# A change to a kernel

A Trainium2 kernel in raw Bass. Each change is traced through the code before it is run; then its result is given, and at the end why.

## The inputs

From the reference program:

~~~python
kernel_name = 'mk_flamingo_gated_d1_seqx_r4_95a286'
~~~

The reference program's inputs, by name, type and shape:

~~~text
x: float32 [8, 512, 256]
ctx_1024: float32 [8, 512, 256]
g_xattn: float32 [1]
g_ffn: float32 [1]
L0_xattn_Wq: float32 [256, 256]
L0_xattn_bq: float32 [256]
L0_xattn_Wk: float32 [256, 256]
L0_xattn_bk: float32 [256]
L0_xattn_Wv: float32 [256, 256]
L0_xattn_bv: float32 [256]
L0_xattn_Wo: float32 [256, 256]
L0_xattn_bo: float32 [256]
L0_ffn_clip_x: float32 [1]
L0_ffn_clip_down: float32 [1]
L0_ffn_w_gate: float32 [704, 256]
L0_ffn_w_up: float32 [704, 256]
L0_ffn_w_down: float32 [256, 704]
~~~

## The kernel

This version passes the check below. Parts that the changes do not touch are left out, as marked.

~~~python
from contextlib import ExitStack
import numpy as np
import concourse.bass as bass
from concourse import mybir
F32 = mybir.dt.float32
BF16 = mybir.dt.bfloat16
I16 = mybir.dt.int16
ALU = mybir.AluOpType
ACT = mybir.ActivationFunctionType
AX = mybir.AxisListType
B, S, D = 8, 512, 256
H, HD = 16, 16
INNER = 704
P = 128
NT = B * S // P
TPB = S // P
KC = D // P
HPU = 4
UPB = H // HPU
NU = B * UPB
TERMS_Q = (0, 0, 0, 1, 1, 2)
TERMS_K = (0, 1, 2, 0, 1, 0)
NTERM = len(TERMS_Q)
ROWS = NTERM * HD
MROWS = 2
COLS = 32
EPS = 1e-5
# ... lines 28 to 36 left out
DMA = 16
def over_batches(eng, body, count, peel_last, peel_first=1):
    for b in range(peel_first):
        body(b)
    with eng.Fori(peel_first, count - 1 if peel_last else count) as b:
        body(b)
    if peel_last:
        body(count - 1)
def wait_if(eng, sem, value):
    if not isinstance(value, int) or value > 0:
        eng.wait_ge(sem, value)
def is_first(b):
    return isinstance(b, int) and b == 0
def beyond_second(b):
    return not isinstance(b, int) or b >= 2
def is_last(b):
    return isinstance(b, int) and b == B - 1
def build(nc, a, scratch, out_dram):
    top = ExitStack()
    with top:
        def sb(stack, name, shape, dt=F32):
            return stack.enter_context(nc.sbuf_tensor(name, shape, dt))
        def ps(stack, name, shape, dt=F32):
            return stack.enter_context(nc.psum_tensor(name, shape, dt))
        def sem(name):
            return top.enter_context(nc.semaphore(name))
        X = sb(top, "X", [P, NT, D])
        V = sb(top, "V", [P, NT, D])
# ... lines 65 to 71 left out
        ident = sb(top, "ident", [P, P])
# ... lines 73 to 92 left out
        LN_CONST = (-1.0 / D, 1.0 / D, EPS, -0.5, -1.0)
        ln_const = sb(top, "ln_const", [P, len(LN_CONST), TPB])
        ln_tmp = [sb(top, f"ln_tmp{i}", [P, TPB]) for i in range(2)]
        ln_const_ready = sem("ln_const_ready")
# ... lines 97 to 103 left out
        def x1_means(pool, b):
            cols = bass.ds(TPB * b, TPB)
            pool.wait_ge(x1_summed, TPB * (b + 1))
            nc.gpsimd.tensor_tensor(negmean1[:, cols], x1_sum[:, cols], ln_const[:, 0, :], ALU.mult).then_inc(x1_centred, 1)
            nc.gpsimd.tensor_tensor(mean[:, cols], x1_sum[:, cols], ln_const[:, 1, :], ALU.mult).then_inc(x1_centred, 1)
        def x1_scale(pool, b, var, done):
            nc.gpsimd.tensor_tensor(ln_tmp[1][:], var, ln_const[:, 2, :], ALU.add).then_inc(ln_step, 1)
            pool.wait_ge(ln_step, done + 1)
            nc.gpsimd.tensor_tensor(rstd[:, bass.ds(TPB * b, TPB)], ln_tmp[1][:], ln_const[:, 3, :], ALU.pow).then_inc(x1_scaled, 1)
        def x1_variance(pool, b):
            pool.wait_ge(x1_squared, TPB * (b + 1))
            wait_if(pool, x1_scaled, b)
            nc.gpsimd.tensor_tensor(ln_tmp[0][:], x1_square[:, bass.ds(TPB * b, TPB)], ln_const[:, 1, :], ALU.mult).then_inc(ln_step, 1)
# ... lines 117 to 124 left out
        q6 = [sb(mid, f"q6_{g}", [ROWS + MROWS, HPU, S], BF16) for g in range(UPB)]
        k6 = [sb(mid, f"k6_{g}", [ROWS + MROWS, HPU, S], BF16) for g in range(UPB)]
        parts = sb(mid, "parts", [P, 4, 3, S], BF16)
        unit_in = [sem(f"unit_in{g}") for g in range(UPB)]
        NLOAD = 2 * NTERM * DMA
        def load_unit(sp, b, g, which=(0, 1)):
            both = ((k6[g], TERMS_K, 2), (q6[g], TERMS_Q, 0))
            for dst, terms, c0 in (both[w] for w in which):
                for t, n in enumerate(terms):
                    src = scratch[n, c0 + g // 2, (g % 2) * 64:(g % 2) * 64 + 64, bass.ds(b * S, S)]
                    sp.dma_start(dst[t * HD:(t + 1) * HD, :, :], src.rearrange("(h d) t -> d h t", d=HD)).then_inc(unit_in[g], DMA)
        work = sb(mid, "work", [P, 4, 2, S])
        bias = sb(mid, "bias", [P, 4])
        cs = sb(mid, "cs", [P, 2, S])
        stA = ExitStack()
        wq = sb(stA, "wq", [P, KC, D])
        wk = sb(stA, "wk", [P, KC, D])
        wv = sb(stA, "wv", [P, KC, D])
# ... lines 143 to 150 stand in the diff
        shift = sb(stA, "shift", [P, TPB])
        psA = ExitStack()
        xT_ps = ps(psA, "xT_ps", [P, KC, S])
        q_ps = ps(psA, "q_ps", [P, 2, S])
        v_ps = ps(psA, "v_ps", [P, TPB, D])
        k_ps = ps(psA, "k_ps", [P, 2, S])
        bias_in = sem("bias_in")
        x0_in = sem("x0_in")
        x1_in = sem("x1_in")
        x2_in = sem("x2_in")
        x_in = sem("x_in")
        k_in = sem("k_in")
        v_in = sem("v_in")
        q_in = sem("q_in")
        gate_in = sem("gate_in")
        late_in = sem("late_in")
        const_ready = sem("const_ready")
# ... lines 168 to 171 left out
        x_stats_ready = sem("x_stats_ready")
        moments_ready = sem("moments_ready")
        x_spread_step = sem("x_spread_step")
        shift_ready = sem("shift_ready")
        xn_ready = sem("xn_ready")
        xT_ready = sem("xT_ready")
        xnT_ready = sem("xnT_ready")
        v_ready = sem("v_ready")
        v_kept = sem("v_kept")
# ... lines 181 to 188 left out
        NSTORE = 3 * DMA
        def rope(dve, b, i):
            h = i % 2
            dve.wait_ge(qk_ready, 2 * b + i // 2 + 1)
            if not is_first(b):
# ... lines 194 to 196 left out
            nc.vector.scalar_tensor_tensor(work[:, i, 0, :], src[:, h, :], bias[:, i:i + 1], cs[:, 0, :], ALU.add, ALU.mult)
            o = i + 1 - 2 * h
            nc.vector.scalar_tensor_tensor(work[:, i, 1, :], src[:, 1 - h, :], bias[:, o:o + 1], cs[:, 1, :], ALU.add, ALU.mult).then_inc(rot_ready, 1)
        def rope_sum(eng, ns, b, i):
            eng.wait_ge(rot_ready, 4 * b + i + 1)
            ns.tensor_tensor(work[:, i, 0, :], work[:, i, 0, :], work[:, i, 1, :], ALU.add if i % 2 else ALU.subtract)\
# ... lines 203 to 210 left out
        def hi_part(act, b, i):
            wait_roped(act, b, i)
            if not is_first(b):
                act.wait_ge(stored[i], NSTORE * b)
            nc.scalar.activation(parts[:, i, 0, :], top_half(work[:, i, 0, :]), ACT.Copy)
# ... lines 216 to 218 left out
        def mid_part(act, b, i):
            act.wait_ge(r1_ready, 4 * b + i + 1)
            nc.scalar.activation(parts[:, i, 1, :], top_half(work[:, i, 1, :]), ACT.Copy).then_inc(mid_ready, 1)
        def lo_part(pool, b, i):
            pool.wait_ge(r1_ready, 4 * b + i + 1)
            if not is_first(b):
# ... lines 225 to 227 left out
        def store(sp, b, i):
            sp.wait_ge(mid_ready, 4 * b + i + 1)
            sp.wait_ge(lo_ready, 4 * b + i + 1)
            for n in range(3):
                sp.dma_start(scr_rows[n, 1 - i // 2, i % 2, :, :, bass.ds(b * S, S)], parts[:, i, n, :]).then_inc(stored[i], DMA)
        CONSTS = 5
        with nc.Block() as block:
            @block.sync
            def _(sp):
                ctx_v = a["ctxT"].rearrange("(c p) t -> p c t", p=P)
                x_v = a["x"].rearrange("(t p) d -> p t d", p=P)
                def load_x(b, arrived):
                    tiles = bass.ds(TPB * b, TPB)
                    sp.dma_start(X[:, tiles, :], x_v[:, tiles, :]).then_inc(arrived, DMA)
                def load_ctx(b):
                    if b >= 2:
                        sp.wait_ge(v_ready, 2 * (b - 1))
                    sp.dma_start(ctx[b % 2][:], ctx_v[:, :, b * S:(b + 1) * S]).then_inc(ctx_in[b % 2], DMA)
# ... lines 246 to 257 left out
                def load_late(lo, hi):
                    for dst, src in late[lo:hi]:
                        sp.dma_start(dst, src).then_inc(late_in, DMA)
                UNITS = {3: (0, 0), 4: (0, 1), 5: (1, 0), 6: (1, 1)}
                def body(b):
                    for i in range(3):
                        store(sp, b - 1, i)
                    if b + 2 < B:
                        load_ctx(b + 2)
                    store(sp, b - 1, 3)
                    if b > 1:
                        load_late(4 * (b - 2), 4 * (b - 1))
                    if b == 3:
                        for i in range(4):
                            sp.wait_ge(stored[i], NSTORE)
                    if b in UNITS:
                        load_unit(sp, 0, UNITS[b][0], (UNITS[b][1],))
                sp.dma_start(wk[:], a["wkT"].rearrange("(c p) n -> p c n", p=P)).then_inc(k_in, DMA)
                load_ctx(0)
                load_x(0, x0_in)
                sp.dma_start(bias[:], a["bkq"]).then_inc(bias_in, DMA)
                sp.dma_start(cs[:], a["rope"]).then_inc(bias_in, DMA)
                sp.dma_start(wv[:], a["wvT"].rearrange("(c p) n -> p c n", p=P)).then_inc(v_in, DMA)
                sp.dma_start(wq[:], a["wqT"].rearrange("(c p) n -> p c n", p=P)).then_inc(q_in, DMA)
                load_x(1, x1_in)
                sp.dma_start(gates[:], a["gates"].partition_broadcast(P)).then_inc(gate_in, DMA)
                load_ctx(1)
                load_x(2, x2_in)
                for b in range(3, B):
                    load_x(b, x_in)
                load_ctx(2)
                for b in range(1, B):
                    body(b)
            @block.tensor
            def _(pe):
                def body(pair, odd):
                    b = 2 * pair + odd
                    pe.wait_ge(ctx_in[odd], DMA * (pair + 1))
                    if is_first(b):
                        pe.wait_ge(k_in, DMA)
                    else:
                        pe.wait_ge(rot_ready, 4 * (b - 1) + 2)
                    for m in range(2):
# ... lines 301 to 324 stand in the diff
                        pe.wait_ge(rot_ready, 4 * (b - 1) + 4)
                    for m in range(2):
                        for c in range(KC):
                            if m == 0:
                                pe.wait_ge(xnT_ready, KC * b + c + 1)
                            last = nc.tensor.matmul(q_ps[:, m, :], wq[:, c, m * P:(m + 1) * P], xnT[:, c, :], start=(c == 0), stop=(c == KC - 1))
                    last.then_inc(qk_ready, 1)
                for odd in range(2):
                    body(0, odd)
                with pe.Fori(1, B // 2) as pair:
                    for odd in range(2):
                        body(pair, odd)
            @block.scalar
            def _(act):
                def normalise(b):
                    act.wait_ge(shift_ready, b + 1)
                    wait_if(act, xT_ready, KC * b)
                    for t in range(TPB):
# ... lines 343 to 349 stand in the diff
                        for i in (2, 3):
                            hi_part(act, b - 1, i)
                    for c in range(KC):
                        act.wait_ge(xT_ready, KC * b + c + 1)
                        if c == 0:
                            wait_if(act, qk_ready, 2 * b)
                        nc.scalar.activation(xnT[:, c, :], xT_ps[:, c, :], ACT.Copy).then_inc(xnT_ready, 1)
# ... lines 357 to 365 stand in the diff
                        normalise(b + 1)
                normalise(0)
                over_batches(act, body, B, True, 2)
                act.wait_ge(gate_in, DMA)
                nc.scalar.activation(tanhg[:], gates[:, 0:2], ACT.Tanh).then_inc(tanh_ready, 1)
                nc.scalar.activation(clipe[:], gates[:, 2:4], ACT.Exp, scale=-1.0).then_inc(tanh_ready, 1)
# ... lines 372 to 415 stand in the diff
            def _(pool):
                def scale_and_shift(b):
# ... lines 418 to 425 stand in the diff
                    nc.gpsimd.tensor_tensor(shift[:], negmean[:], x_rstd[:], ALU.mult).then_inc(shift_ready, 1)
                def body(b):
                    if not is_first(b):
                        lo_part(pool, b - 1, 0)
                        rope_sum(pool, nc.gpsimd, b - 1, 2)
                        for i in (1, 2, 3):
                            lo_part(pool, b - 1, i)
                    for i in (0, 1):
                        rope_sum(pool, nc.gpsimd, b, i)
                    if not is_last(b):
                        scale_and_shift(b + 1)
                for i, value in enumerate(LN_CONST):
                    nc.gpsimd.memset(ln_const[:, i, :], value).then_inc(ln_const_ready, 1)
                for m, value in ((ident, 0.0), (identb, 0.0), (onesf, 1.0)):
                    nc.gpsimd.memset(m[:], value).then_inc(const_ready, 1)
                pool.wait_ge(const_ready, 3)
# ... lines 442 to 455 stand in the diff
        stB = ExitStack()
        prob = [sb(stB, f"prob{i}", [P, HPU, S]) for i in range(2)]
        v_u = [sb(stB, f"v_u{i}", [P, TPB, HPU, 32]) for i in range(2)]
        negm = [sb(stB, f"negm{i}", [P, HPU * TPB]) for i in range(2)]
        msplit = [sb(stB, f"msplit{i}", [P, 2, HPU * TPB], BF16) for i in range(2)]
        mrow = [sb(stB, f"mrow{i}", [2 * HPU * TPB, P], BF16) for i in range(2)]
        turned = sb(stB, "turned", [P, QB, 32])
        recip = sb(stB, "recip", [P, QB])
        normal = [sb(stB, f"normal{c}", [P, QB, 32]) for c in range(KC)]
        attnT = [sb(stB, f"attnT{c}", [P, S]) for c in range(KC)]
        diag = sb(stB, "diag", [P, KC, P])
        unused = [sb(stB, f"unused{i}", [P, D], BF16) for i in range(2)]
        table_out = sb(stB, "table_out", [P, 1])
        psB = ExitStack()
        mx_ps = [ps(psB, f"mx_ps{i}", [P, 2, S]) for i in range(2)]
        pv_ps = ps(psB, "pv_ps", [P, S])
        st_ps = [ps(psB, f"st_ps{i}", [P, S]) for i in range(3)]
        mrow_in = [sem(f"mrow_in{g}") for g in range(UPB)]
# ... lines 474 to 510 left out
        def wait_score_bank(eng, b, g, i):
            n = 16 * (UPB * b + g)
            if slot(i) == TURN_SLOT + 3 and not (is_last(b) and g == 3):
                eng.wait_ge(mrow_ready, UPB * b + g + 2)
            elif i < 3:
                if not (is_first(b) and g == 0):
# ... lines 517 to 528 left out
        def is_tail(b):
            return isinstance(b, int) and b == B
        with nc.Block() as block:
            @block.sync
            def _(sp):
                def max_rows(n, g):
                    sp.wait_ge(mrow_ready, n + 1)
                    for i in range(MROWS):
                        sp.dma_start(q6[g][ROWS + i:ROWS + i + 1, :, :].rearrange("o h (t p) -> o (h t) p", p=P),
                                     mrow[g % 2][i * HPU * TPB:(i + 1) * HPU * TPB, :]).then_inc(mrow_in[g], DMA)
                def body(b):
                    for g in range(UPB):
                        u = UPB * b + g
                        nb, ng = (b + 1, g - 1) if g else (b, 3)
                        if not (is_last(b) and g):
                            if not (is_first(b) and g == 0):
                                sp.wait_ge(st_ready, 16 * u)
                            load_unit(sp, nb, ng)
                        if not (is_last(b) and g == 3):
                            max_rows(u + 1, (g + 1) % UPB)
# ... lines 549 to 554 left out
                over_batches(sp, body, B, True)
            @block.tensor
            def _(pe):
                def scores(b, g, kt, h):
                    i = HPU * kt + h
                    wait_score_bank(pe, b, g, i)
                    for lo in range(0, P, COLS):
                        last = nc.tensor.matmul(score_bank(i)[lo:lo + COLS, :], k6[g][:, h, kt * P + lo:kt * P + lo + COLS], q6[g][:, h, :],
                                                start=True, stop=True)
                    last.then_inc(st_ready, 1)
                def query_scores(b, g, h, j, pair):
                    for qt in (2 * j, 2 * j + 1):
                        for lo in range(0, P, COLS):
                            last = nc.tensor.matmul(pair[lo:lo + COLS, qt % 2, :], q6[g][0:ROWS, h, qt * P + lo:qt * P + lo + COLS], k6[g][0:ROWS, h, :],
                                                    start=True, stop=True)
                    last.then_inc(mx_ready, 1)
                def ahead_scores(b, g, kt, j):
                    mb, mg = (b, g + 2) if g < 2 else (b + 1, g - 2)
                    n = 8 * (UPB * mb + mg) + 2 * kt + j
                    if g in (1, 2) and kt == 2 and j == 1:
                        if not is_first(b):
# ... lines 576 to 579 left out
                def weigh(b, g, kt):
                    u = UPB * b + g
                    pe.wait_ge(exp_done, 16 * u + HPU * (kt + 1))
                    if kt == 0:
                        pe.wait_ge(v_unit, u + 1)
                        if not (is_first(b) and g == 0):
# ... lines 586 to 590 left out
                def max_transpose(b, g):
                    u = UPB * b + g
# ... lines 593 to 612 left out
                def project(b, hf):
# ... lines 614 to 617 left out
                    elif is_last(b) and hf == 1:
                        pe.wait_ge(mx_read, 8 * NU)
                    else:
                        pe.wait_ge(mx_read, 8 * (UPB * b + hf + 3) + 3)
# ... lines 622 to 628 left out
                def body(b):
                    for g in range(UPB):
                        u = UPB * b + g
                        mb, mg = (b, g + 2) if g < 2 else (b + 1, g - 2)
                        ahead = not (is_last(b) and g >= 2)
                        if ahead:
                            pe.wait_ge(unit_in[mg], NLOAD * (mb + 1))
                        pe.wait_ge(mrow_in[g], MROWS * DMA * (b + 1))
                        for kt in range(TPB):
                            for h in range(HPU):
                                scores(b, g, kt, h)
                                if ahead and h in (0, 2):
                                    ahead_scores(b, g, kt, h // 2)
                            if kt:
                                weigh(b, g, kt - 1)
                            elif not (is_first(b) and g == 0):
                                weigh(*((b, g - 1) if g else (b - 1, 3)), 3)
                            if is_last(b) and g >= 2 and 4 * (g - 2) + kt < NWT:
                                weight_transpose(4 * (g - 2) + kt)
                            if is_last(b) and g == 3 and kt == 1:
                                down_scales()
                            if kt == 0 and not (is_last(b) and g == 3):
                                max_transpose(b, g)
                            if not is_first(b):
                                if kt == 1 and g in (1, 2):
                                    project(b, g - 1)
# ... lines 655 to 670 left out
                over_batches(pe, body, B, True)
# ... lines 672 to 675 left out
            def _(act):
                def exps(b, g, kt, hs):
                    s = TPB * (UPB * b + g) + kt
                    for h in hs:
                        act.wait_ge(st_ready, HPU * s + h + 1)
                        if h == 0 and not (is_first(b) and g == 0 and kt < 2):
                            act.wait_ge(pv_done, s - 1)
                        nc.scalar.activation(prob[kt % 2][:, h, :], score_bank(HPU * kt + h)[:], ACT.Exp, scale=SCALE).then_inc(exp_done, 1)
                def take_max(b, g):
                    act.wait_ge(maxT_ready, UPB * b + g + 2)
                    nc.scalar.activation(mrow[(g + 1) % 2][:], turn_bank, ACT.Copy).then_inc(mrow_ready, 1)
                def x1_total(b, t):
                    act.wait_ge(x1_ready, 2 * b + t // 2 + 1)
                    T = bass.ds(TPB * b + t, 1)
                    nc.scalar.activation(unused[t % 2][:], X[:, T, :].rearrange("p o d -> p (o d)"), ACT.Copy, accum_out=x1_sum[:, T]).then_inc(x1_summed, 1)
                def x1_spread(b, t):
                    act.wait_ge(x1_centred, 2 * b + 2)
                    T = bass.ds(TPB * b + t, 1)
                    nc.scalar.activation(unused[t % 2][:], X[:, T, :].rearrange("p o d -> p (o d)"), ACT.Square, bias=negmean1[:, T],
                                         accum_out=x1_square[:, T]).then_inc(x1_squared, 1)
                def body(b):
                    for g in range(UPB):
                        for kt in range(TPB):
                            exps(b, g, kt, (0, 1))
                            if not is_first(b):
                                if g in (1, 2) and kt == 3:
                                    x1_total(b - 1, 2 * (g - 1))
                                if g in (2, 3) and kt == 0:
                                    x1_total(b - 1, 2 * (g - 2) + 1)
                                if g == 3 and kt > 1:
                                    x1_spread(b - 1, kt - 2)
                            if beyond_second(b) and g == 0 and kt < 2:
                                x1_spread(b - 2, kt + 2)
                            exps(b, g, kt, (2, 3))
                            if kt == 0 and not (is_last(b) and g == 3):
                                take_max(b, g)
# ... lines 712 to 728 left out
            def _(dve):
                def maxima(b, g, h, j, pair):
                    dve.wait_ge(mx_ready, 8 * (UPB * b + g) + 2 * h + j + 1)
                    lo = h * TPB + 2 * j
                    nc.vector.tensor_reduce(negm[g % 2][:, lo:lo + 2], pair[:], op=ALU.max, axis=AX.X, negate=True).then_inc(mx_read, 1)
                def turn_out(b, g):
                    u = UPB * b + g
                    dve.wait_ge(pv_done, TPB * u)
                    if not (is_first(b) and g == 1):
                        dve.wait_ge(normal_ready, u - 1)
                    nc.vector.transpose(turned[:].rearrange("p k e -> p (k e)"), pv_ps[:]).then_inc(outT_ready, 1)
                def invert_sums(b, g):
                    u = UPB * b + g
                    dve.wait_ge(outT_ready, u)
                    nc.vector.reciprocal(recip[:], turned[:, :, HD]).then_inc(recip_ready, 1)
                def turn_back(b, c):
                    dve.wait_ge(normal_ready, UPB * b + 2 * c + 2)
                    if not is_first(b):
                        dve.wait_ge(wo_ready, 2 * b)
                    nc.vector.transpose(attnT[c][:], normal[c][:].rearrange("p k e -> p (k e)")).then_inc(attnT_ready, 1)
                def residual(b, hf):
                    dve.wait_ge(wo_ready, 2 * (b - 1) + hf + 1)
                    dve.wait_ge(xb_ready, b)
                    xt = X[:, bass.ds(TPB * (b - 1) + 2 * hf, 2), :]
                    src = project_bank(b, hf)
                    nc.vector.tensor_tensor(xt, src.rearrange("p (t d) -> p t d", t=2), xt, ALU.add).then_inc(x1_ready, 1)
                def x1_statistics(hf):
                    dve.wait_ge(x1_ready, 2 * (B - 1) + hf + 1)
                    for t in (2 * hf, 2 * hf + 1):
                        nc.vector.bn_stats(stats[:, t, :], X[:, TPB * (B - 1) + t, :]).then_inc(tail_stats, 1)
                def x1_normalise(b, centre):
                    dve.wait_ge(x1_scaled, b + 1)
                    for t in range(TPB):
                        T = TPB * b + t
                        nc.vector.tensor_scalar(V[:, T, :], X[:, T, :], centre(t), rstd[:, T:T + 1], ALU.subtract, ALU.mult).then_inc(xn_done, 1)
# ... lines 764 to 766 left out
                def body(b):
                    for g in range(UPB):
                        mb, mg = (b, g + 2) if g < 2 else (b + 1, g - 2)
                        ahead = not (is_last(b) and g >= 2)
                        for kt in range(TPB):
                            if kt == 1 and not (is_first(b) and g == 0):
                                turn_out(b, g)
                            if kt == 2 and g in (1, 2) and not is_first(b):
                                residual(b, g - 1)
                            if ahead:
                                maxima(mb, mg, kt, 0, pair_bank(g, kt, 0))
                            if kt == 1 and not (is_first(b) and g == 0):
                                invert_sums(b, g)
                            if ahead:
                                maxima(mb, mg, kt, 1, pair_bank(g, kt, 1))
                            if kt == 3 and g == 0 and not is_first(b):
                                turn_back(b - 1, 1)
                            if kt == 3 and g == 2:
                                turn_back(b, 0)
                            if is_last(b) and g >= 2 and TPB * (g - 2) + kt < B - 2:
                                x1_largest(TPB * (g - 2) + kt)
                            if is_first(b):
                                weight_maxima(TPB * g + kt)
                            if is_last(b) and g >= 2 and 4 * (g - 2) + kt < NWT:
                                keep_weights(4 * (g - 2) + kt)
                            if is_last(b) and g == 3 and kt == 1:
                                dve.wait_ge(ds_ready, 1)
                                nc.vector.tensor_scalar(dscale[:], ds_ps, tanhg[:, 1:2], None, ALU.mult).then_inc(ds_read, 1)
                pieces = [(wgT[:].rearrange("p c (i q) -> p (c i) q", q=P), 0, 12), (wuT[:].rearrange("p c (i q) -> p (c i) q", q=P), 12, 24),
                          (wdT[:].rearrange("p i (c q) -> p (i c) q", q=P), 24, 36)]
                def weight_maxima(n):
                    if n == 0:
                        dve.wait_ge(late_in, 11 * DMA)
                    if n < 12:
                        nc.vector.tensor_reduce(wmax[:, n:n + 1], wf[:, n, :], op=ALU.max, axis=AX.X, apply_absolute_value=True).then_inc(w_step, 1)
# ... lines 802 to 805 left out
                    elif n == 14:
# ... lines 807 to 811 left out
                        nc.vector.tensor_scalar(clips[:], clipe[:], 1.0, QMAX, ALU.add, ALU.mult).then_inc(clip_step, 1)
# ... lines 813 to 830 left out
                nc.vector.tensor_tensor(bo_b[:], wobv_ps, bo_raw[:], ALU.add).then_inc(bo_ready, 1)
# ... lines 832 to 835 left out
                nc.vector.tensor_scalar(bo_b[:], bo_b[:], tanhg[:, 0:1], None, ALU.mult).then_inc(bo_ready, 1)
# ... lines 837 to 856 left out
            def _(pool):
                pool.wait_ge(late_in, 11 * DMA)
                for c in range(KC):
                    nc.gpsimd.tensor_tensor(bv_rep[:, c, :], onesf[:], bv_col[:, c:c + 1].broadcast_to([P, P]), ALU.mult).then_inc(bv_ready, 1)
# ... lines 861 to 872 left out
                def split_max(b, g):
# ... lines 874 to 877 left out
                    nc.gpsimd.tensor_tensor(msplit[g % 2][:, 0, :], negm[g % 2][:], onesf[:, 0:HPU * TPB], ALU.mult).then_inc(msplit_step, 1)
# ... lines 879 to 886 left out
                def normalise(b, g):
# ... lines 888 to 893 left out
                    nc.gpsimd.tensor_tensor(normal[c][:, :, j * HD:(j + 1) * HD], turned[:, :, 0:HD],
                                            recip[:].unsqueeze(2).broadcast_to([P, QB, HD]), ALU.mult).then_inc(normal_ready, 1)
                def prepare_weights(g):
                    if g == 0:
                        nc.gpsimd.tensor_tensor(woT[:], wo_raw[:], tanhg[:, 0:1].unsqueeze(2).broadcast_to([P, KC, D]), ALU.mult).then_inc(woT_ready, 1)
# ... lines 899 to 902 left out
                    if g == 2:
                        for c in range(KC):
                            nc.gpsimd.tensor_tensor(diag[:, c, :], ident[:], wscale[:, WD + c:WD + c + 1].broadcast_to([P, P]), ALU.mult).then_inc(diag_ready, 1)
# ... lines 906 to 908 left out
                    if g == 3:
                        pool.wait_ge(w_step, 2 * NIC + KC + 3)
                        nc.gpsimd.tensor_scalar(wfq[:], wf[:], -MAGIC, 1.0, ALU.add, ALU.mult).then_inc(w_int, 1)
                def body(b):
                    for g in range(UPB):
                        if not (is_last(b) and g == 3):
                            nb, ng = (b, g + 1) if g < 3 else (b + 1, 0)
                            split_max(nb, ng)
                            unit_values(nb, ng)
                        if not (is_first(b) and g == 0):
                            normalise(b, g)
                        if isinstance(b, int) and b == 1:
                            prepare_weights(g)
                        if g == 0 and beyond_second(b):
                            x1_variance(pool, b - 2)
                            x1_normalise(b - 2)
                        if g == 3 and not is_first(b):
                            x1_means(pool, b - 1)
                        if g == 2:
                            for t in range(TPB):
                                xt = X[:, bass.ds(TPB * b + t, 1), :].rearrange("p o d -> p (o d)")
                                last = nc.gpsimd.tensor_tensor(xt, xt, bo_b[:], ALU.add)
                            last.then_inc(xb_ready, 1)
                def x1_normalise(b):
# ... lines 933 to 935 left out
                    nc.gpsimd.tensor_tensor(V[:, tiles, :], X[:, tiles, :], m, ALU.subtract).then_inc(xn_step, 1)
                    pool.wait_ge(xn_step, b + 1)
                    nc.gpsimd.tensor_tensor(V[:, tiles, :], V[:, tiles, :], s, ALU.mult).then_inc(xn_done, TPB)
# ... lines 939 to 1035 left out
        with nc.Block() as block:
            @block.tensor
            def _(pe):
                def spread(n):
                    pe.wait_ge(amax_ready, n + 1)
                    nc.tensor.transpose(spread_ps, amax[:, n:n + 1].broadcast_to([P, P]), ident[:]).then_inc(spread_ready, 1)
# ... lines 1042 to 1052 left out
                def body(p):
                    for s, (ck, c) in enumerate(SLOT):
                        if s == 0:
                            pe.wait_ge(xqT_kept[0], p + 1)
                        if s == NI:
                            pe.wait_ge(xqT_kept[1], p + 1)
                        gp, gs = ring_user(p, s, GR)
                        if not no_slot(gp):
                            pe.wait_ge(sil_ready, SLOTS * gp + gs + 1)
                        up, us = ring_user(p, s, UR)
                        if not no_slot(up):
                            if us in BY_POOL:
                                pe.wait_ge(upb_ready, NPOOL * up + BY_POOL.index(us) + 1)
                            else:
                                wait_product(pe, up, us)
                        for dst, w in ((g_ps[s % GR], wgT), (u_ps[s % UR], wuT)):
                            if ck is None:
                                for k in range(2):
                                    lo = NI * P + k * REST
                                    for kc in range(KC):
                                        last = nc.tensor.matmul(dst[k * REST:(k + 1) * REST, :], w[:, kc, lo:lo + REST], xqT[k][:, kc, :],
                                                                start=(kc == 0), stop=(kc == KC - 1))
                            else:
                                for kc in range(KC):
                                    last = nc.tensor.matmul(dst, w[:, kc, c * P:(c + 1) * P], xqT[ck][:, kc, :],
                                                            start=(kc == 0), stop=(kc == KC - 1))
                        last.then_inc(gu_ready, 1)
                        if s == 1:
                            transpose_chunk(p, 1)
                        if s == 7 and not last_pair(p):
                            transpose_chunk(p + 1, 0)
# ... lines 1084 to 1104 left out
            def _(act):
                def body(p):
                    for s, (ck, c) in enumerate(SLOT):
                        act.wait_ge(gu_ready, SLOTS * p + s + 1)
                        up, us = ring_user(p, s, UR)
                        if not no_slot(up):
                            wait_product(act, up, us)
                        nc.scalar.activation(sil[s % UR], g_ps[s % GR], ACT.Silu, scale=gscale[:, c:c + 1]).then_inc(sil_ready, 1)
                        if s in BY_POOL:
                            j = BY_POOL.index(s)
                            bp, bj = ring_user(p, j, UBR, NPOOL)
                            if not no_slot(bp):
                                act.wait_ge(hg_ready, NPOOL * bp + bj + 1)
                            nc.scalar.activation(upb[j % UBR], u_ps[s % UR], ACT.Copy, scale=gscale[:, NIC + c:NIC + c + 1]).then_inc(upb_ready, 1)
                        if s == 7 and not last_pair(p):
                            keep_chunk(p + 1)
                def keep_chunk(p):
                    act.wait_ge(xqT_ready, 2 * p + 1)
                    nc.scalar.activation(xqT[0], xqT_ps, ACT.Copy).then_inc(xqT_kept[0], 1)
                def scale_h(m):
# ... lines 1125 to 1128 left out
                    nc.scalar.activation(hi[m % HR][:, 0:hi_ - lo, :], hst[:, s0 + lo:s0 + hi_, :], ACT.Copy, scale=ainv[:, 1:2]).then_inc(hs_ready, 1)
                act.wait_ge(ascale_ready, 1)
                nc.scalar.activation(xi[1], V[:, 4:8, :], ACT.Copy, scale=ainv[:, 0:1]).then_inc(xs0_ready[1], 1)
# ... lines 1132 to 1138 left out
            def _(dve):
                def scales(n):
                    dve.wait_ge(spread_ready, n + 1)
                    nc.vector.tensor_reduce(gmax[:, n:n + 1], spread_ps, op=ALU.max, axis=AX.X).then_inc(gmax_ready, 1)
                    dve.wait_ge(gmax_ready, n + 1)
                    nc.vector.tensor_scalar(ascale[:, n:n + 1], gmax[:, n:n + 1], clips[:, n:n + 1], None, ALU.mult).then_inc(ascale_step, 1)
# ... lines 1145 to 1164 left out
                def body(p):
                    for s, (ck, c) in enumerate(SLOT):
                        if s not in BY_POOL:
                            n = SLOTS * p + s
                            dve.wait_ge(sil_ready, n + 1)
                            nc.vector.scalar_tensor_tensor(hst[:, bass.ds(n, 1), :].rearrange("p o t -> p (o t)"), u_ps[s % UR],
                                                           gscale[:, NIC + c:NIC + c + 1], sil[s % UR], ALU.mult, ALU.mult).then_inc(hv_ready, 1)
                        if s in LARGEST:
                            back, j = LARGEST[s]
                            if not no_slot(p - back):
                                largest(p - back, j)
                        if s == 2:
                            keep_chunk(p)
                        if not last_pair(p):
                            if s == 3:
                                clip_x(p + 1, 0)
                            if s == 7:
                                clip_x(p + 1, 1)
# ... lines 1183 to 1190 left out
                def scale_out(n, t0, t1):
                    dve.wait_ge(y_ready, 2 * n + t1 // 2)
                    nc.vector.tensor_tensor(y1[n % 2][:, t0:t1, :], y_ps[n % YR][:, t0:t1, :],
                                            dscale[:].unsqueeze(1).broadcast_to([P, t1 - t0, D]), ALU.mult).then_inc(y1_ready, 1)
                def residual(n, t0, t1, done):
                    dve.wait_ge(y1_ready, done)
                    x = X[:, 4 * n + t0:4 * n + t1, :]
                    nc.vector.tensor_tensor(x, y1[n % 2][:, t0:t1, :], x, ALU.add).then_inc(out_ready, 1)
                nc.vector.tensor_reduce(amax[:, 0:1], xmax[:], op=ALU.max, axis=AX.X).then_inc(amax_ready, 1)
                scales(0)
                dve.wait_ge(ascale_ready, 1)
                nc.vector.tensor_scalar(xi[0], V[:, 0:4, :], ainv[:, 0:1], None, ALU.mult).then_inc(xs0_ready[0], 1)
                clip_x(0, 0)
                nc.vector.tensor_scalar(gscale[:], wscale[:, 0:2 * NIC], ascale[:, 0:1], None, ALU.mult).then_inc(gscale_ready, 1)
# ... lines 1205 to 1209 left out
                nc.vector.tensor_reduce(amax[:, 1:2], hmax[:], op=ALU.max, axis=AX.X).then_inc(amax_ready, 1)
                scales(1)
                nc.vector.tensor_scalar(dscale[:], dscale[:], ascale[:, 1:2], None, ALU.mult).then_inc(dscale_ready, 1)
# ... lines 1213 to 1226 left out
            def _(pool):
                def scale_chunk(p, k):
                    pool.wait_ge(xq_ready, 2 * (p - 1) + k + 1)
                    nc.gpsimd.tensor_scalar(xi[k], V[:, bass.ds(8 * p + 4 * k, 4), :], ainv[:, 0:1], None, ALU.mult).then_inc(xs_ready, 1)
                for p in range(PAIRS):
                    for j, s in enumerate(BY_POOL):
                        pool.wait_ge(upb_ready, NPOOL * p + j + 1)
                        nc.gpsimd.tensor_tensor(hst[:, bass.ds(SLOTS * p + s, 1), :].rearrange("p o t -> p (o t)"), upb[j % UBR], sil[s % UR],
                                                ALU.mult).then_inc(hg_ready, 1)
# ... lines 1236 to 1238 left out
            def _(sp):
                out_v = out_dram.rearrange("(t p) d -> p t d", p=P)
                def send(t0, t1, ready):
                    sp.wait_ge(out_ready, ready)
                    sp.dma_start(out_v[:, t0:t1, :], X[:, t0:t1, :]).then_inc(out_done, DMA)
# ... lines 1244 to 1247 left out
                sp.wait_ge(out_done, (NCH + 1) * DMA)
# ... lines 1249 to 1257 left out
    both = np.stack([np.cos(freq), np.sin(freq)], axis=1).astype(np.float32)
# ... lines 1259 to 1282 left out
~~~

## The check

Each version is built for the chip and then run in the instruction-level simulator with its race detector on. The run must end, and the outputs must be finite and agree with the reference within bounds. A version can fail by a data race, a semaphore race, a deadlock, NaN or inf, wrong values, a read of memory that it has not written, or a refusal by the build. The simulator fills memory that was never written with NaN and refuses most reads of bytes that still belong to an earlier tile.

## Change 1, to the kernel above

~~~diff
--- before.py
+++ after.py
@@ -143,8 +143,8 @@
         ctx = [sb(stA, f"ctx{i}", [P, KC, S]) for i in range(2)]
         xn = sb(stA, "xn", [P, TPB, D])
         xnT = sb(stA, "xnT", [P, KC, S])
-        x_stats = sb(stA, "x_stats", [P, TPB, 6])
-        moments = sb(stA, "moments", [P, TPB, 2])
+        x_stats = sb(stA, "x_stats", [P, 2, TPB, 6])
+        moments = sb(stA, "moments", [P, 2, TPB, 2])
         x_spread = sb(stA, "x_spread", [P, TPB])
         x_rstd = sb(stA, "x_rstd", [P, TPB])
         negmean = sb(stA, "negmean", [P, TPB])
@@ -301,24 +301,32 @@
                         for c in range(KC):
                             last = nc.tensor.matmul(k_ps[:, m, :], wk[:, c, m * P:(m + 1) * P], ctx[odd][:, c, :], start=(c == 0), stop=(c == KC - 1))
                     last.then_inc(qk_ready, 1)
+                    def turn_x():
+                        if is_first(b):
+                            pe.wait_ge(const_ready, CONSTS)
+                        pe.wait_ge(xn_ready, TPB * (b + 1))
+                        for c in range(KC):
+                            if not is_first(b):
+                                pe.wait_ge(xnT_ready, KC * (b - 1) + c + 1)
+                            for t in range(TPB):
+                                last = nc.tensor.transpose(xT_ps[:, c, t * P:(t + 1) * P], xn[:, t, c * P:(c + 1) * P], ident[:])
+                            last.then_inc(xT_ready, 1)
+                    def project_v():
+                        if is_first(b):
+                            pe.wait_ge(v_in, DMA)
+                        for j in range(2):
+                            if not is_first(b):
+                                pe.wait_ge(v_kept, 2 * (b - 1) + j + 1)
+                            for t in (2 * j, 2 * j + 1):
+                                for c in range(KC):
+                                    last = nc.tensor.matmul(v_ps[:, t, :], ctx[odd][:, c, t * P:(t + 1) * P], wv[:, c, :], start=(c == 0), stop=(c == KC - 1))
+                            last.then_inc(v_ready, 1)
                     if is_first(b):
-                        pe.wait_ge(const_ready, CONSTS)
-                    pe.wait_ge(xn_ready, TPB * (b + 1))
-                    for c in range(KC):
-                        if not is_first(b):
-                            pe.wait_ge(xnT_ready, KC * (b - 1) + c + 1)
-                        for t in range(TPB):
-                            last = nc.tensor.transpose(xT_ps[:, c, t * P:(t + 1) * P], xn[:, t, c * P:(c + 1) * P], ident[:])
-                        last.then_inc(xT_ready, 1)
-                    if is_first(b):
-                        pe.wait_ge(v_in, DMA)
-                    for j in range(2):
-                        if not is_first(b):
-                            pe.wait_ge(v_kept, 2 * (b - 1) + j + 1)
-                        for t in (2 * j, 2 * j + 1):
-                            for c in range(KC):
-                                last = nc.tensor.matmul(v_ps[:, t, :], ctx[odd][:, c, t * P:(t + 1) * P], wv[:, c, :], start=(c == 0), stop=(c == KC - 1))
-                        last.then_inc(v_ready, 1)
+                        project_v()
+                        turn_x()
+                    else:
+                        turn_x()
+                        project_v()
                     if is_first(b):
                         pe.wait_ge(q_in, DMA)
                     else:
@@ -343,7 +351,13 @@
                         T = TPB * b + t
                         nc.scalar.activation(xn[:, t, :], X[:, bass.ds(T, 1), :].rearrange("p o d -> p (o d)"), ACT.Identity,
                                              bias=shift[:, t:t + 1], scale=x_rstd[:, t:t + 1]).then_inc(xn_ready, 1)
+                def keep_v(b):
+                    for j in range(2):
+                        act.wait_ge(v_ready, 2 * b + j + 1)
+                        nc.scalar.activation(V[:, bass.ds(TPB * b + 2 * j, 2), :], v_ps[:, 2 * j:2 * j + 2, :], ACT.Copy).then_inc(v_kept, 1)
                 def body(b):
+                    if is_first(b):
+                        keep_v(b)
                     if not is_first(b):
                         for i in (0, 1):
                             mid_part(act, b - 1, i)
@@ -357,9 +371,8 @@
                     if not is_first(b):
                         for i in (2, 3):
                             mid_part(act, b - 1, i)
-                    for j in range(2):
-                        act.wait_ge(v_ready, 2 * b + j + 1)
-                        nc.scalar.activation(V[:, bass.ds(TPB * b + 2 * j, 2), :], v_ps[:, 2 * j:2 * j + 2, :], ACT.Copy).then_inc(v_kept, 1)
+                    if not is_first(b):
+                        keep_v(b)
                     for i in (0, 1):
                         hi_part(act, b, i)
                     if not is_last(b):
@@ -372,44 +385,51 @@
             @block.vector
             def _(dve):
                 def statistics(b, ts):
+                    if 0 in ts:
+                        if b < 3:
+                            dve.wait_ge((x0_in, x1_in, x2_in)[b], DMA)
+                        else:
+                            dve.wait_ge(x_in, DMA * (B - 3))
+                        if b >= 2:
+                            dve.wait_ge(moments_ready, b - 1)
                     for t in ts:
-                        nc.vector.bn_stats(x_stats[:, t, :], X[:, bass.ds(TPB * b + t, 1), :].rearrange("p o d -> p (o d)")).then_inc(x_stats_ready, 1)
-                def x_moments():
+                        nc.vector.bn_stats(x_stats[:, b % 2, t, :], X[:, TPB * b + t, :]).then_inc(x_stats_ready, 1)
+                def x_moments(b):
+                    dve.wait_ge(x_stats_ready, TPB * (b + 1))
+                    if b >= 2:
+                        dve.wait_ge(shift_ready, b - 1)
                     for t in range(TPB):
-                        last = nc.vector.bn_aggr(moments[:, t, :], x_stats[:, t, :])
+                        last = nc.vector.bn_aggr(moments[:, b % 2, t, :], x_stats[:, b % 2, t, :])
                     last.then_inc(moments_ready, 1)
                 def body(b):
-                    ahead = not is_last(b)
-                    if not is_first(b):
+                    ahead = b + 2 < B
+                    if b:
                         for i in (2, 3):
                             rope(dve, b - 1, i)
-                    if ahead:
-                        if isinstance(b, int) and b < 2:
-                            dve.wait_ge((x1_in, x2_in)[b], DMA)
-                        else:
-                            dve.wait_ge(x_in, DMA * (B - 3))
-                        dve.wait_ge(shift_ready, b + 1)
-                        statistics(b + 1, (0, 1))
-                    if not is_first(b):
+                        if ahead:
+                            statistics(b + 2, (0, 1))
                         rope_sum(dve, nc.vector, b - 1, 3)
-                    if ahead:
-                        statistics(b + 1, (2, 3))
-                        dve.wait_ge(x_stats_ready, TPB * (b + 2))
-                    if not is_first(b):
+                        if ahead:
+                            statistics(b + 2, (2, 3))
                         for i in (2, 3):
                             rest_part(dve, nc.vector, b - 1, i)
-                    if ahead:
-                        x_moments()
+                        if ahead:
+                            x_moments(b + 2)
                     for i in (0, 1):
                         rope(dve, b, i)
+                    if b == 0:
+                        statistics(1, range(TPB))
+                        x_moments(1)
                     for i in (0, 1):
                         rest_part(dve, nc.vector, b, i)
-                dve.wait_ge(x0_in, DMA)
+                    if b == 0:
+                        statistics(2, range(TPB))
+                        x_moments(2)
                 statistics(0, range(TPB))
-                dve.wait_ge(x_stats_ready, TPB)
-                x_moments()
+                x_moments(0)
                 dve.wait_ge(bias_in, 2 * DMA)
-                over_batches(dve, body, B, True, 2)
+                for b in range(B):
+                    body(b)
                 for i in (2, 3):
                     rope(dve, B - 1, i)
             @block.gpsimd
@@ -418,8 +438,8 @@
                     pool.wait_ge(moments_ready, b + 1)
                     if not is_first(b):
                         pool.wait_ge(xn_ready, TPB * b)
-                    nc.gpsimd.tensor_tensor(x_spread[:], moments[:, :, 1], ln_const[:, 2, :], ALU.add).then_inc(x_spread_step, 1)
-                    nc.gpsimd.tensor_tensor(negmean[:], moments[:, :, 0], ln_const[:, 4, :], ALU.mult).then_inc(x_spread_step, 1)
+                    nc.gpsimd.tensor_tensor(x_spread[:], moments[:, b % 2, :, 1], ln_const[:, 2, :], ALU.add).then_inc(x_spread_step, 1)
+                    nc.gpsimd.tensor_tensor(negmean[:], moments[:, b % 2, :, 0], ln_const[:, 4, :], ALU.mult).then_inc(x_spread_step, 1)
                     pool.wait_ge(x_spread_step, 3 * b + 2)
                     nc.gpsimd.tensor_tensor(x_rstd[:], x_spread[:], ln_const[:, 3, :], ALU.pow).then_inc(x_spread_step, 1)
                     pool.wait_ge(x_spread_step, 3 * b + 3)
@@ -442,14 +462,15 @@
                 for m in (ident, identb):
                     nc.gpsimd.affine_select(out=m[:], in_=m[:], compare_op=ALU.not_equal, fill=1.0, base=0,
                                             pattern=[[-1, P]], channel_multiplier=1).then_inc(const_ready, 1)
+                for g in range(UPB):
+                    last = nc.gpsimd.memset(k6[g][ROWS:ROWS + MROWS, :, :], 1.0)
+                last.then_inc(const_ready, 1)
                 pool.wait_ge(ln_const_ready, len(LN_CONST))
                 scale_and_shift(0)
                 pool.wait_ge(shift_ready, 1)
-                for g in range(UPB):
-                    last = nc.gpsimd.memset(k6[g][ROWS:ROWS + MROWS, :, :], 1.0)
-                last.then_inc(const_ready, 1)
                 pool.wait_ge(const_ready, CONSTS + 1)
-                over_batches(pool, body, B, True, 2)
+                for b in range(B):
+                    body(b)
         psA.close()
         stA.close()
         QB = S // 32
~~~

### Trace

1. The hunks in order.
- h1: `x_stats` becomes [P,2,TPB,6] and `moments` [P,2,TPB,2], two slots each.
- h2: PE body split into `turn_x` (xT_ps; const_ready, xn_ready, xnT_ready, xT_ready) and `project_v` (v_ps; v_in, v_kept, v_ready); swapped for b=0.
- h3, h4: ScalarE `keep_v` (V, v_ps; v_ready, v_kept) moves to the head of body(0).
- h5: VectorE statistics run two batches ahead in slot b%2; waits on x*_in, moments_ready, x_stats_ready, shift_ready; loop unrolled.
- h6: GpSimd reads `moments[:, b % 2, :, k]`.
- h7: k6 memsets move before `scale_and_shift(0)`; pool loop unrolled.

2. h1 space. TPB=4. x_stats grows from 96 to 192 bytes per partition, moments from 32 to 64. The growth is 128 bytes; the total cannot be formed.

3. h7, const_ready counts. Three memsets give 3. `pool.wait_ge(const_ready, 3)` follows, then two `affine_select` give 4 and 5, and the last k6 memset gives 6. This agrees with `CONSTS = 5` and `CONSTS + 1`.
In the passing order these lines stood between the affine_selects and the sixth increment: `pool.wait_ge(ln_const_ready, 5)`, `scale_and_shift(0)` with its waits on x_spread_step 2 and 3, and `pool.wait_ge(shift_ready, 1)`. The sixth increment was therefore issued only after Pool had waited on the completion of three stages of later Pool instructions. Now the four k6 memsets directly follow the affine_selects with no wait in between.

4. Who waits on 5? PE in `turn_x`: `pe.wait_ge(const_ready, CONSTS)`, before transposes that read `ident[:]`. The intended set is 3 memsets, the ident select and the identb select. Can another set of increments reach 5? After the wait for 3, three increments are outstanding with no wait among them: select(ident), select(identb), memset(k6[3]). Any two of them make 5. The Trainium skill, GPSIMD Engine Reference, states that consecutive Pool instructions are no barrier between the Q7 cores, that a core starts the next instruction once its own share is done, and that an instruction completes when all eight cores have signalled. It gives no general statement that the completion increments of Pool instructions land in issue order. The k6 memsets cover partitions 96 and 97 only (ROWS = 6·16 = 96), while the selects cover all 128. With no wait ordering the sixth increment after the fourth and fifth, and if these could land out of issue order, the value 5 could be read as {select(ident), memset} or {select(identb), memset}. In the second case `ident` is not known to be finished. The per-core in-order execution makes this unlikely on silicon. The removed position of `pool.wait_ge(shift_ready, 1)` had no purpose other than to fence those memsets, which indicates that the passing code needed the fence. The suspicion is that the wait for 5 is now one that different increments can meet.

5. Does another PE wait fix the set before that line? For b=0 PE runs the k matmuls, then `project_v`, then `pe.wait_ge(const_ready, CONSTS)`. The waits before it are ctx_in, k_in and v_in, all DMA semaphores with no link to Pool. `pe.wait_ge(xn_ready, 4)`, which depends on shift_ready, comes after the const wait. It would order the `ident` read in time behind `scale_and_shift(0)`, but it does not bear on the earlier wait. The suspicion of step 4 remains open.

6. h7, pool's own wait. `pool.wait_ge(const_ready, 6)` needs every increment, so it is unambiguous. `pool.wait_ge(shift_ready, 1)` stays and is met by scale_and_shift(0). The unrolled loop makes b an int, which `b % 2` uses; `is_first` and `is_last` behave as before.

7. h5, x_stats slots. VectorE order: statistics(0), x_moments(0); body(0): statistics(1), x_moments(1), statistics(2), x_moments(2); body(1): batch 3; up to body(5): batch 7, since ahead needs b+2<8. The x_stats_ready count after batch n is 4(n+1), matching `TPB * (b + 1)`, and batch n+1 is issued only after that wait. statistics(2) rewrites slot 0, read by x_moments(0): `moments_ready >= 1`. statistics(3) waits for 2, statistics(7) for 6, which is x_moments(5), slot 1. Is `moments_ready >= 1` ambiguous with x_moments(1) also issued? That increment follows `dve.wait_ge(x_stats_ready, 8)` on later VectorE instructions, the same fencing the passing code has. Inputs: x1_in, x2_in at 16, and x_in at 80 for five loads. Each slot is covered.

8. h5 and h6, moments slots. x_moments(2) writes slot 0 after `shift_ready >= 1`. scale_and_shift(0) reads slot 0 in two ops, both complete at `x_spread_step >= 2`, before the shift increment. x_moments(7) waits for 6, which is scale_and_shift(5), slot 1. Pool reads slot b%2 after `moments_ready >= b + 1`; x_moments(b+1) may have run on the other slot, and x_moments(b+2) is held until shift b+1. The operand `moments[:, s, :, 1]` is [P,4] in SBUF, legal for GpSimd. No unordered access here.

9. Deadlock. Body(0): x_moments(2) needs shift 1, produced in the pool prologue from moments 1. Body(1): x_moments(3) needs shift 2 from pool body(0), which needs rot_ready 1 and 2 (VectorE body(0)), moments 2 and xn_ready 4 (normalise(0)). All precede. Body(b): x_moments(b+2) needs shift b+1 from the end of pool body(b-1), the same count the removed `dve.wait_ge(shift_ready, b + 1)` demanded earlier in the body. `rest_part` and `wait_roped` are left out. No cycle appears in the printed lines.

10. h2 to h4. For b=0 PE gives v_ready 1, 2 before turn_x; ScalarE runs normalise(0), giving xn_ready 4, then keep_v(0) waits on v_ready 1 and 2, which need only v_in and ctx. PSUM: xT_ps takes 2 banks, q_ps 2, v_ps 4·256·4 = 4096 bytes, 2 banks, one per j; k_ps 2. ScalarE reads v_ps bank 0 while PE writes bank 1 or xT_ps, different banks. At b=1, j=0 PE waits v_kept 1 before rewriting bank 0, and v_kept 2 for bank 1. `load_ctx(2)` waits v_ready 2, which follows the k matmuls; the Trainium skill, TensorE: Matmul & The Clock Gate, states that matmuls complete in program order, so ctx[0] is free. These hunks hold.

11. Weighing. Slots, counts and banks of h1 to h6 close on printed waits. The one open finding is h7: the sixth const_ready increment lost the fence that stood between it and the fourth and fifth, and the suspicion is that PE's wait for 5 in batch 0 can be met by different sets. It arises at the very start of the run. A pass follows only if same-engine Pool increments are taken as ordered. The forecast is a semaphore race on const_ready.

Verdict before the run: it fails with a semaphore race (chance of passing: 40 in 100).

### Result

The version failed with a data race.

~~~text
RaceCondition: Serialization hazard (Pool instruction with Q7 core 6 writing SBUF partitions 96-111 then Pool instruction with Q7 core 0 writing SBUF partitions 96-111): the earlier instruction is Pool instruction #15 and engine Pool is only synchronized with Pool instructions through #12 when the current instruction issues; two Q7 cores both reading, or both writing, the same 16 SBUF partitions at the same time can corrupt data and hang the Pool engine (seen on trn2 hardware). Make the Pool engine wait for the earlier instruction's completion before it issues the current one.
Earlier instruction:
I-1001 :  PL TensorScalarAffineSelect out=[dt.bfloat16@identb_set:[[128, 128], [1, 128]]] in=[R[Pool_val_1065353216_1002], dt.bfloat16@identb_set:[[128, 128], [1, 128]]] base=0 pattern=[[-1, 128]] channel_multiplier=1 compare_op=AluOpType.not_equal fill_value=nan  update:S[const_ready]++1
Current instruction:
I-1004 :  PL Memset out=[dt.bfloat16@k6_0_set+196608:[[2048, 2], [1, 2048]]] mode=Const constant=16256 
~~~

## Trying a fix

Pool instruction #15, the `identb` select, covers 128 partitions, so core 6 writes 96-111. The memset of `k6[0]` starts at `ROWS` = 96; cores are counted from there, so core 0 writes 96-97. Pool is synchronized only through #12, by `pool.wait_ge(const_ready, 3)`. Change 1 moved the memsets directly behind the selects, before `scale_and_shift(0)` and its waits. A repair needs completion of both selects: 3 + 2 = `CONSTS` on `const_ready`, before the first memset. The same slip lies on the other side: `scale_and_shift(0)` runs core 6 on 96-111 while core 0 may still fill `k6`. `pool.wait_ge(const_ready, CONSTS + 1)` must therefore precede it. Two waits keep the memsets where the change put them; moving them back would undo that.

~~~diff
--- before.py
+++ after.py
@@ -463,11 +463,12 @@
                     nc.gpsimd.affine_select(out=m[:], in_=m[:], compare_op=ALU.not_equal, fill=1.0, base=0,
                                             pattern=[[-1, P]], channel_multiplier=1).then_inc(const_ready, 1)
+                pool.wait_ge(const_ready, CONSTS)
                 for g in range(UPB):
                     last = nc.gpsimd.memset(k6[g][ROWS:ROWS + MROWS, :, :], 1.0)
                 last.then_inc(const_ready, 1)
+                pool.wait_ge(const_ready, CONSTS + 1)
                 pool.wait_ge(ln_const_ready, len(LN_CONST))
                 scale_and_shift(0)
                 pool.wait_ge(shift_ready, 1)
-                pool.wait_ge(const_ready, CONSTS + 1)
                 for b in range(B):
                     body(b)
~~~

Both edges of the four memsets are now fenced. The first wait counts five increments, all issued before it, and the sixth comes after them, which also settles the wait for `CONSTS` on the tensor engine. The second counts all six. Neither wait needs another engine, so no cycle arises, and no space is added. What remains is a fault hidden elsewhere, in the two-slot statistics or in left-out lines met by the unrolled loops. Chance of passing: 85 in 100.

The patched version passed the check.

The pass confirms that the two waits together clear the check; the patched version was not run on a chip. They cure the fault with real completion waits and keep the change's early memsets. They give up the overlap, across Q7 cores, of selects with memsets and of memsets with `scale_and_shift(0)`. No run tested either wait alone, so the need for the moved `CONSTS + 1` wait is argued from the code, not proven.

## Why change 1 failed

The deciding rule comes from the message: two Q7 cores must not both write, or both read, the same 16 partitions at once, even in different tensors. Program order on Pool does not prevent it, for the Trainium skill, GPSIMD Engine Reference, states that each core starts the next instruction when its own share is done.

Before the change, the waits on `x_spread_step` and `shift_ready` in and after `scale_and_shift(0)` stood between the selects and the memsets, and counted Pool instructions issued after the selects. The `CONSTS + 1` wait then fenced the memsets from `body`.

The message reports that such a clash can corrupt data and hang the Pool engine, as seen on trn2.

The trace in hindsight. Step 3 found the place: "the four k6 memsets directly follow the affine_selects with no wait in between". Step 4 noted partitions 96 and 97 but asked only which increments reach 5. "The per-core in-order execution makes this unlikely on silicon" speaks of the order of increments; which core serves partition 96 in each instruction was never asked. Its claim that the old `shift_ready` wait "had no purpose other than to fence those memsets" pointed at the lost protection, but not at what it protected.

Step 6 closed on "needs every increment, so it is unambiguous" and missed that this wait stood after `scale_and_shift(0)`, leaving its writes unfenced against the memsets.

Step 11 names the wrong fault: ordered increments alone would still leave the two writes with no wait between them. The semaphore race on `const_ready` was not reported, and the run stopped at the data race, so it does not settle whether one would be. In the patched version the question is closed: the sixth increment is ordered after Pool's own wait for 5, hence after the five that PE counts. The counts in steps 2, 7, 9 and 10 hold on recount. Step 10 says that `v_ready` 1 and 2 "need only v_in and ctx"; they also need `k_in`, since PE waits for it and runs the k matmuls before `project_v`. That load waits on no other engine, so no cycle follows.

To carry over. When a GpSimd instruction is moved, compare its start partition with those of the GpSimd instructions before and after it. Where the starts differ so that two different cores would both write, or both read, the same 16 partitions, even in other tensors, a completion wait or an explicit drain must stand between the two instructions. List the waits that fenced it at its old position.
